# A change to a kernel

A Trainium2 kernel in Tile. Each change is traced through the code before it is run; then its result is given, and at the end why.

## The inputs

From the reference program:

~~~python
kernel_name = 'mk_metaformer_d2_conv_nchw128_0a6681'
~~~

The reference program's inputs, by name, type and shape:

~~~text
x: float32 [2, 128, 64, 64]
L0_conv_b1_offw: float32 [2, 128, 1, 1]
L0_conv_b1_offb: float32 [2]
L0_conv_b1_modw: float32 [1, 128, 1, 1]
L0_conv_b1_modb: float32 [1]
L0_conv_b1_regw: float32 [256, 128, 1, 1]
L0_conv_b1_gng: float32 [256]
L0_conv_b1_gnb: float32 [256]
L0_conv_b2_offw: float32 [2, 128, 1, 1]
L0_conv_b2_offb: float32 [2]
L0_conv_b2_modw: float32 [1, 128, 1, 1]
L0_conv_b2_modb: float32 [1]
L0_conv_b2_regw: float32 [256, 128, 1, 1]
L0_conv_b2_gng: float32 [256]
L0_conv_b2_gnb: float32 [256]
L0_conv_b3_offw: float32 [18, 128, 3, 3]
L0_conv_b3_offb: float32 [18]
L0_conv_b3_modw: float32 [9, 128, 3, 3]
L0_conv_b3_modb: float32 [9]
L0_conv_b3_regw: float32 [256, 128, 3, 3]
L0_conv_b3_gng: float32 [256]
L0_conv_b3_gnb: float32 [256]
L0_conv_b4_offw: float32 [98, 128, 7, 7]
L0_conv_b4_offb: float32 [98]
L0_conv_b4_modw: float32 [49, 128, 7, 7]
L0_conv_b4_modb: float32 [49]
L0_conv_b4_regw: float32 [256, 128, 7, 7]
L0_conv_b4_gng: float32 [256]
L0_conv_b4_gnb: float32 [256]
L0_conv_pool_w: float32 [256, 128, 1, 1]
L0_conv_pool_gng: float32 [256]
L0_conv_pool_gnb: float32 [256]
L0_conv_fuse_w: float32 [128, 1280, 1, 1]
L0_conv_fuse_gng: float32 [128]
L0_conv_fuse_gnb: float32 [128]
L0_ffn_router_w: float32 [128, 8]
L0_ffn_router_b: float32 [8]
L0_ffn_expert_w: float32 [8, 128, 128]
L0_ffn_expert_b: float32 [8, 128]
L1_conv_in_proj_w: float32 [512, 128]
L1_conv_dwconv_w: float32 [512, 1, 5, 5]
L1_conv_conv1d_w: float32 [256, 1, 4]
L1_conv_conv1d_b: float32 [256]
L1_conv_x_proj_w: float32 [40, 256]
L1_conv_dt_proj_w: float32 [256, 8]
L1_conv_dt_proj_b: float32 [256]
L1_conv_A_log: float32 [256, 16]
L1_conv_D: float32 [256]
L1_conv_out_proj_w: float32 [128, 256]
L1_conv_ca_fc1_w: float32 [16, 256]
L1_conv_ca_fc2_w: float32 [256, 16]
L1_conv_sa_conv_w: float32 [1, 2, 7]
L1_ffn_gate_w: float32 [64, 128]
L1_ffn_gate_b: float32 [64]
L1_ffn_weight1: float32 [64, 129, 512]
L1_ffn_weight2: float32 [64, 513, 128]
~~~

## The kernel

This version passes the check below. Parts that the changes do not touch are left out, as marked.

~~~python
import functools
from collections import deque
from contextlib import ExitStack
import concourse.bass as bass
import concourse.tile as tile
from concourse import mybir
from concourse._compat import with_exitstack
F32 = mybir.dt.float32
I32 = mybir.dt.int32
AF = mybir.ActivationFunctionType
ALU = mybir.AluOpType
AX = mybir.AxisListType
PSUM = bass.MemoryType.PSUM
ET = mybir.EngineType
DRAM = bass.MemoryType.DRAM
P = 128
B = 2
C = 128
H = W = 64
N = H * W
NT = N // P
GT = 4
OT = 2
HT = 30
NG = NT // GT
BRANCH = [(1, 0), (1, 0), (3, 1), (7, 3)]
TAPS = [(j, ky, kx, p) for j, (k, p) in enumerate(BRANCH) for ky in range(k) for kx in range(k)]
NTAP = len(TAPS)
FIRST = [0, 1, 2, 11]
NO = 3 * NTAP
RS = 10
TW = H + 3
E0 = 8
E1 = 64
HID = 512
DS = 16
LC = 512
CONV_TAPS = [(ky, kx) for ky in range(7) for kx in range(7)]
RING = [(ky, kx) for ky, kx in CONV_TAPS if 2 <= ky <= 4 and 2 <= kx <= 4 and (ky, kx) != (3, 3)]
OUTER = [(ky, kx) for ky, kx in CONV_TAPS if not (2 <= ky <= 4 and 2 <= kx <= 4)]
LINEAR = (-0.41456760816817084, 0.9999999999999997)
SQUARES = [
# ... lines 43 to 47 left out
class Env:
    def __init__(self, tc, ctx, d):
        self.tc, self.nc, self.d = tc, tc.nc, d
        cp = ctx.enter_context(tc.tile_pool(name="const", bufs=1))
        nc = self.nc
        self.ident = cp.tile([P, P], F32, name="ident")
        nc.sync.dma_start(out=self.ident, in_=d["c_ident"])
        self.gm16 = cp.tile([P, P], F32, name="gm16")
        nc.sync.dma_start(out=self.gm16, in_=d["c_gm16"])
        self.gm8 = cp.tile([P, P], F32, name="gm8")
        nc.sync.dma_start(out=self.gm8, in_=d["c_gm8"])
        self.zero = cp.tile([P, 1024], F32, name="zero")
        nc.vector.memset(self.zero, 0.0)
def rstd_of(nc, out, var, eps):
    nc.vector.tensor_scalar(out, var, eps, None, ALU.add)
    nc.scalar.activation(out, out, AF.Sqrt)
    nc.vector.reciprocal(out, out)
def token_norm_gen(env, pool, tag, src, dst, eps):
    nc = env.nc
    st = pool.tile([P, GT, 6], F32, name=tag + "_st", tag=tag + "_st")
    mv = pool.tile([P, GT, 2], F32, name=tag + "_mv", tag=tag + "_mv")
    rs = pool.tile([P, GT], F32, name=tag + "_rs", tag=tag + "_rs")
# ... lines 70 to 80 left out
def token_norm(*args):
    for _ in token_norm_gen(*args):
        pass
def transpose4(nc, ident, ps, srcs):
    for j, s in enumerate(srcs):
        nc.tensor.transpose(ps[:, j, :], s, ident)
def group_coefs_gen(env, pool, pp, mv, gamma, beta, gm, k, eps, tag):
    nc = env.nc
    new = lambda t: pool.tile([P, k], F32, name=f"{tag}_{t}", tag=f"{tag}_{t}")
    m, v, mg, d, sc, sh = (new(t) for t in ("m", "v", "mg", "d", "sc", "sh"))
    ps = pp.tile([P, 2, k], F32, name=tag + "_ps", tag="m")
    nc.vector.tensor_copy(m, mv[:, :, 0])
    nc.tensor.matmul(ps[:, 0, :], gm, m, start=True, stop=True)
    yield
    nc.vector.tensor_copy(mg, ps[:, 0, :])
    nc.vector.tensor_tensor(d, m, mg, ALU.subtract)
    nc.vector.tensor_tensor(d, d, d, ALU.mult)
    nc.vector.tensor_tensor(d, d, mv[:, :, 1], ALU.add)
    nc.tensor.matmul(ps[:, 1, :], gm, d, start=True, stop=True)
    yield
    nc.vector.tensor_copy(v, ps[:, 1, :])
    rstd_of(nc, v, v, eps)
    yield
# ... lines 104 to 108 left out
    def __init__(self):
        self.todo = deque()
    def add(self, *gens):
        self.todo.extend(gens)
    def step(self):
        while self.todo:
            try:
                next(self.todo[0])
                return
            except StopIteration:
                self.todo.popleft()
    def drain(self):
        while self.todo:
            self.step()
def mixed(gens, n):
    todo, live = deque(gens), deque()
    while todo or live:
        if todo and len(live) < n:
            live.append(todo.popleft())
        gen = live.popleft()
        try:
            next(gen)
            live.append(gen)
            yield
        except StopIteration:
            pass
def together(gens, n):
    for _ in mixed(gens, n):
        pass
class L0Conv:
    def __init__(self, env, ctx, x1):
        tc, nc, d = env.tc, env.nc, env.d
        self.env, self.x1 = env, x1
        pool = lambda name, bufs, **kw: ctx.enter_context(tc.tile_pool(name=name, bufs=bufs, **kw))
        wp = pool("l0w", 1)
        self.dp = pool("l0d", 1, space=DRAM)
        self.gn = wp.tile([P, 2, 10], F32, name="gn")
        self.gnf = wp.tile([P, 2], F32, name="gnf")
        self.stats = [wp.tile([P, 8, NG, 6], F32, name=f"stats{b}") for b in range(B)]
        self.xm = [wp.tile([P, 1], F32, name=f"xm{b}") for b in range(B)]
        self.table = [self.dp.tile([TW * TW, 4 * C], F32, name=f"table{b}", tag=f"table{b}") for b in range(B)]
        self.yd = [self.dp.tile([8, P, N], F32, name=f"yd{b}", tag=f"yd{b}") for b in range(B)]
        self.xp = [self.dp.tile([P, H + 6, W + 6], F32, name=f"xp{b}", tag=f"xp{b}") for b in range(B)]
        self.fd = [self.dp.tile([P, N], F32, name=f"fd{b}", tag=f"fd{b}") for b in range(B)]
        dram = lambda name, shape, dt: self.dp.tile(shape, dt, name=name, tag=name)
# ... lines 154 to 156 left out
    def open_offsets(self, pool):
        wp = pool("l0a", 1)
        self.wcen = wp.tile([P, NO], F32, name="wcen")
        self.wring = wp.tile([P, 8, 174], F32, name="wring")
        self.wout = wp.tile([P, 40, 147], F32, name="wout")
        self.obias = wp.tile([P, NO], F32, name="obias")
        self.base = wp.tile([P, OT, 2 * NTAP], F32, name="base")
        self.ring = wp.tile([P, 7, RS + 1, W], F32, name="ring")
        self.padc = [wp.tile([P, 8, W + 6], F32, name=f"padc{i}") for i in range(2)]
        self.xsum = wp.tile([P, NG], F32, name="xsum")
        self.sp = pool("l0n", 1)
        self.op = pool("l0o", 1)
    def load_weights(self):
        nc, d = self.env.nc, self.env.d
        nc.scalar.dma_start(out=self.wcen, in_=d["wcen"])
        nc.scalar.dma_start(out=self.wring, in_=d["wring"])
        nc.scalar.dma_start(out=self.wout, in_=d["wout"])
        nc.scalar.dma_start(out=self.obias, in_=d["obias"].partition_broadcast(P))
        nc.scalar.dma_start(out=self.base, in_=d["c_base"])
        nc.scalar.dma_start(out=self.gn, in_=d["gn"])
        nc.scalar.dma_start(out=self.gnf, in_=d["gnf"])
        nc.scalar.dma_start(out=self.regw, in_=d["regw"])
# ... lines 179 to 192 left out
    def norm(self, b, pp, tag):
        for g in range(NG):
            yield from self.norm_group(b, g, self.sp, pp, tag)
        yield from self.norm_end(b)
    def norm_group(self, b, g, sp, pp, tag):
# ... lines 198 to 200 left out
        xc = sp.tile([P, 512], F32, name="xc")
        nc.sync.dma_start(out=xc, in_=env.d["x"][b, :, g * 512 : (g + 1) * 512])
        yield
        pt = pp.tile([P, GT, P], F32, name="nrm_pt", tag=tag)
        transpose4(nc, env.ident, pt, [xc[:, j * P : (j + 1) * P] for j in range(GT)])
        xn = sp.tile([P, GT, C], F32, name="xn")
# ... lines 207 to 209 left out
        pb = pp.tile([P, GT, P], F32, name="pad_pt", tag=tag)
# ... lines 211 to 225 left out
    def norm_end(self, b):
        nc = self.env.nc
        xm = self.xm[b]
        nc.vector.tensor_reduce(xm, self.xsum, AX.X, ALU.add)
        nc.vector.tensor_scalar(xm, xm, 1.0 / N, None, ALU.mult)
        self.normed.add(b)
        yield
    def offset_stream(self, runs):
        nc = self.env.nc
        chain = iter(())
        for b, g, dst in runs:
# ... lines 237 to 243 left out
            for k in range(GT):
# ... lines 245 to 255 left out
                if k % OT == 0:
                    raw = self.op.tile([P, OT, NO], F32, name="raw")
                nc.vector.tensor_tensor(raw[:, k % OT, :], self.po, self.obias, ALU.add)
                yield
                if k % OT == OT - 1:
                    for _ in chain:
                        yield
                    o = slice(k - OT + 1, k + 1)
                    store = (b, g, idx, w4) if dst is None and k == GT - 1 else None
                    chain = self.corners(g * GT + k - OT + 1, raw, idx[:, o, :], w4[:, o, :, :], store)
        for _ in chain:
            yield
    def rows(self, b, y0, n):
        stage = self.sp.tile([P, 8, W + 6], F32, name="stage", bufs=1)
        self.env.nc.sync.dma_start(out=stage[:, :n, :], in_=self.xp[b][:, y0 : y0 + n, :])
        return stage
    def to_ring(self, stage, s, n):
        nc = self.env.nc
        for kx in range(7):
            nc.scalar.copy(self.ring[:, kx, s : s + n, :], stage[:, :n, kx : kx + W])
        if s == 0 and n == 2:
            nc.scalar.copy(self.ring[:, :, RS, :], self.ring[:, :, 0, :])
    def products(self, r0):
        nc = self.env.nc
        po = self.po = self.p_f.tile([P, NO], F32, name="po")
        def win(ky, kx):
            s = (r0 + ky) % RS
            return self.ring[:, kx, s : s + 2, :].rearrange("p y x -> p (y x)")
# ... lines 284 to 291 left out
    def corners(self, t0, raw, idx, w4, store):
        nc, sp = self.env.nc, self.op
        yxm = sp.tile([P, 3, OT, NTAP], F32, name="yxm")
        for i, (k, _) in enumerate(BRANCH):
            o, n = 3 * FIRST[i], k * k
            for s in range(3):
# ... lines 298 to 302 left out
                elif s == 1:
                    nc.vector.tensor_tensor(dst, bs, src, ALU.add)
                else:
                    nc.scalar.activation(dst, src, AF.Sigmoid)
            if i % 2:
# ... lines 308 to 311 left out
        ii = sp.tile([P, n], I32, name="ii")
        fl = sp.tile([P, n], F32, name="fl")
        up = sp.tile([P, n], F32, name="up")
        fr = sp.tile([P, n], F32, name="fr")
# ... lines 316 to 326 left out
        wy = sp.tile([P, 2, n], F32, name="wy")
# ... lines 328 to 330 left out
        row = sp.tile([P, n], F32, name="row")
        nc.vector.tensor_scalar(row, fl[:, 0:n], float(TW), float(2 * TW + 2), ALU.mult, ALU.add)
        nc.vector.tensor_tensor(idx.rearrange("p j t -> p (j t)"), row, fl[:, n:], ALU.add)
        yield
        wf = w4.rearrange("p j t q -> p (j t) q")
        for q in range(4):
            wx = (fr if q % 2 else up)[:, n:]
            nc.vector.tensor_tensor(wf[:, :, q], wy[:, q // 2, :], wx, ALU.mult)
            if q % 2:
                yield
        if store:
            b, g, idx, w4 = store
            nc.sync.dma_start(out=self.idxd[b, g], in_=idx)
            nc.sync.dma_start(out=self.w4d[b, g], in_=w4)
        yield
    def new_group(self, pool):
        w4 = pool.tile([P, GT, NTAP, 4], F32, name="w4")
        idx = pool.tile([P, GT, NTAP], I32, name="idx")
        return idx, w4
    def load_group(self, b, g):
        nc = self.env.nc
        idx, w4 = self.new_group(self.ip)
        nc.sync.dma_start(out=idx, in_=self.idxd[b, g])
        nc.sync.dma_start(out=w4, in_=self.w4d[b, g])
        return idx, w4
    def run(self, build, after):
        env, tc, nc = self.env, self.env.tc, self.env.nc
        pools = lambda ctx: lambda name, bufs, **kw: ctx.enter_context(tc.tile_pool(name=name, bufs=bufs, **kw))
        with ExitStack() as ctx:
            pool = pools(ctx)
            self.regw = pool("l0rw", 1).tile([P, NTAP, 256], F32, name="regw")
            self.ip = pool("l0i", 2)
            self.vp = pool("l0v", 4)
            self.stp = pool("l0s", 2)
            first = ctx.enter_context(ExitStack())
            self.open_offsets(pools(first))
            for i in range(2):
                nc.vector.memset(self.padc[i], 0.0)
            self.zero_table(0)
            with (
                tc.tile_pool(name="nrm", bufs=3) as sp,
                tc.tile_pool(name="nrmp", bufs=4, space=PSUM) as pp,
            ):
                together([self.norm_group(0, g, sp, pp, "nrm") for g in range(NG)], 3)
            self.load_weights()
            self.zero_table(1)
            for _ in self.norm_end(0):
                pass
            self.p_w = pool("l0pw", 1, space=PSUM)
            self.p_r = pool("l0pr", 1, space=PSUM)
            self.p_t = pool("l0pt", 1, space=PSUM)
            self.p_o = pool("l0py", 2, space=PSUM)
            psum = ctx.enter_context(ExitStack())
            self.p_m = pools(psum)("l0pm", 1, space=PSUM)
            self.p_f = pools(psum)("l0po", 1, space=PSUM)
            cur = self.new_group(self.ip)
            for _ in self.offset_stream([(0, 0, cur)]):
                pass
            conv, rest = Side(), Side()
            self.late = None
            rest.add(self.norm(1, self.p_m, "misc"), build)
            ahead = {}
            def runs():
                for g in range(1, NG):
                    ahead[g] = self.new_group(self.ip)
                    yield 0, g, ahead[g]
                    yield 1, g - 1, None
                yield 1, NG - 1, None
            conv.add(self.offset_stream(runs()))
            for g in range(NG):
                self.sample(0, g, *cur, conv, rest, 2)
                cur = ahead.get(g + 1)
            conv.drain()
            rest.drain()
            psum.close()
            first.close()
            side = ctx.enter_context(tc.tile_pool(name="l0ps", bufs=2, space=PSUM))
            rest.add(after(0, side))
            cur = self.load_group(1, 0)
            for g in range(NG):
                nxt = self.load_group(1, g + 1) if g + 1 < NG else None
                self.sample(1, g, *cur, conv, rest, 1)
                cur = nxt
            self.late()
            rest.drain()
    def sample(self, b, g, idx, w4, conv, rest, pace):
        env, nc = self.env, self.env.nc
        pw = None
        for br, (k, _) in enumerate(BRANCH):
            for t in range(FIRST[br], FIRST[br] + k * k):
                tw = t % HT
                if tw == 0:
                    pw = self.p_w.tile([P, GT, HT, 4], F32, name="pw")
                    nc.vector.tensor_copy(pw, w4[:, :, t : t + HT, :])
                v = self.vp.tile([P, GT, 4 * C], F32, name="v")
                for j in range(GT):
                    nc.gpsimd.indirect_dma_start(
                        out=v[:, j, :],
                        out_offset=None,
                        in_=self.table[b],
                        in_offset=bass.IndirectOffsetOnAxis(ap=idx[:, j, t : t + 1], axis=0),
                    )
                v4 = v.rearrange("p j (q c) -> p j q c", q=4)
                w = lambda q: pw[:, :, tw, q : q + 2].unsqueeze(3).to_broadcast([P, GT, 2, C])
                low = self.p_r.tile([P, GT, 2, C], F32, name="low")
                up = v4[:, :, 0:2, :]
                nc.vector.tensor_tensor(low, v4[:, :, 2:4, :], w(2), ALU.mult)
                nc.vector.tensor_tensor(up, up, w(0), ALU.mult)
                nc.vector.tensor_tensor(up, up, low, ALU.add)
                conv.step()
                for _ in range(pace):
                    rest.step()
                if self.late:
                    self.late()
                pt = self.p_t.tile([P, GT, P], F32, name="pst")
                for j in range(GT):
                    for q in range(2):
                        nc.tensor.matmul(
                            pt[:, j, :],
                            v4[:, j, q, :],
                            env.ident,
                            is_transpose=True,
                            start=j == 0 and q == 0,
                            stop=j == GT - 1 and q == 1,
                        )
                st = self.stp.tile([P, 512], F32, name="st")
                nc.scalar.copy(st, pt.rearrange("p j t -> p (j t)"))
                self.late = functools.partial(self.product, b, g, br, t, st)
    def product(self, b, g, br, t, st):
        nc = self.env.nc
        first, last = t == FIRST[br], t == FIRST[br] + BRANCH[br][0] ** 2 - 1
        if first:
            self.out = [self.p_o.tile([P, 512], F32, name="out") for _ in range(2)]
        for half in range(2):
            nc.tensor.matmul(
                self.out[half], self.regw[:, t, half * P : (half + 1) * P], st, start=first, stop=last
            )
        if last:
            for half in range(2):
                r = 2 * br + half
                ys = self.stp.tile([P, 512], F32, name="ys")
                nc.scalar.copy(ys, self.out[half])
                nc.vector.bn_stats(self.stats[b][:, r, g, :], ys)
                nc.sync.dma_start(out=self.yd[b][r, :, g * 512 : (g + 1) * 512], in_=ys)
    def finish(self, b, fp, sp, pp, cs):
        env, nc, d = self.env, self.env.nc, self.env.d
        x1, stats, xm = self.x1[b], self.stats[b], self.xm[b]
        ps = lambda shape, name: pp.tile(shape, F32, name=name, tag="m")
        fw = fp.tile([P, 10, C], F32, name="fw")
        pw = fp.tile([P, 256], F32, name="pwl")
        nc.sync.dma_start(out=fw, in_=d["fuse_w"])
        nc.sync.dma_start(out=pw, in_=d["pool_w"])
        mv = fp.tile([P, 10, 2], F32, name="mv")
        for i in range(8):
            nc.vector.bn_aggr(mv[:, i, :], stats[:, i, :, :])
            if i % 4 == 3:
                yield
        nc.vector.memset(mv[:, 8:10, 1], 0.0)
        px = ps([P, 2], "px")
        for half in range(2):
            nc.tensor.matmul(px[:, half : half + 1], pw[:, half * P : (half + 1) * P], xm, start=True, stop=True)
        nc.vector.tensor_copy(mv[:, 8:10, 0], px)
        yield
        coefs = group_coefs_gen(env, fp, pp, mv, self.gn[:, 0, :], self.gn[:, 1, :], env.gm16, 10, 1e-5, "ga")
        sc, sh = yield from coefs
        x5 = fp.tile([P, 2], F32, name="x5")
        nc.vector.tensor_tensor(x5, mv[:, 8:10, 0], sc[:, 8:10], ALU.mult)
        nc.vector.tensor_tensor(x5, x5, sh[:, 8:10], ALU.add)
        nc.vector.tensor_scalar(x5, x5, 0.0, None, ALU.max)
        yield
        pf = ps([P, 1], "pf")
        for half in range(2):
            nc.tensor.matmul(pf, fw[:, 8 + half, :], x5[:, half : half + 1], start=half == 0, stop=half == 1)
        fv = fp.tile([P, 1], F32, name="fv")
        nc.vector.tensor_copy(fv, pf)
        yield
        nk = N // cs
        fst = fp.tile([P, nk, 6], F32, name="fst")
        for g in range(nk):
            cut = slice(g * cs, (g + 1) * cs)
            yc = sp.tile([P, 8, cs], F32, name="yc")
            nc.sync.dma_start(out=yc, in_=self.yd[b][:, :, cut].rearrange("r p t -> p r t"))
            yield
            po = ps([P, cs], "pfo")
            for i in range(10):
                if i >= 2:
                    nc.tensor.matmul(po, fw[:, i - 2, :], yc[:, i - 2, :], start=i == 2, stop=i == 9)
                if i < 8:
                    nc.scalar.activation(
                        yc[:, i, :], yc[:, i, :], AF.Relu, bias=sh[:, i : i + 1], scale=sc[:, i : i + 1]
                    )
                if i % 2:
                    yield
            fa = sp.tile([P, 512], F32, name="fa")
            nc.scalar.activation(fa[:, :cs], po, AF.Identity, bias=fv)
            nc.vector.bn_stats(fst[:, g, :], fa[:, :cs])
            nc.sync.dma_start(out=self.fd[b][:, cut], in_=fa[:, :cs])
        yield
        fmv = fp.tile([P, 1, 2], F32, name="fmv")
        nc.vector.bn_aggr(fmv[:, 0, :], fst)
        coefs = group_coefs_gen(env, fp, pp, fmv, self.gnf[:, 0:1], self.gnf[:, 1:2], env.gm8, 1, 1e-5, "gf")
        sc, sh = yield from coefs
        for g in range(NG):
            cut = slice(g * 512, (g + 1) * 512)
            xc = sp.tile([P, 512], F32, name="xr")
            nc.sync.dma_start(out=xc, in_=d["x"][b, :, cut])
            fa = sp.tile([P, 512], F32, name="fa")
            nc.sync.dma_start(out=fa, in_=self.fd[b][:, cut])
            yield
            nc.scalar.activation(fa, fa, AF.Relu, bias=sh, scale=sc)
            nc.vector.tensor_tensor(xc, fa, xc, ALU.add)
            nc.sync.dma_start(out=x1[:, cut], in_=xc)
            yield
class L0Ffn:
    def __init__(self, env, dp, wp, gp):
        nc, d = env.nc, env.d
        self.env, self.dp, self.gp = env, dp, gp
        self.rw = wp.tile([P, E0], F32, name="rw")
        self.rb = wp.tile([P, E0], F32, name="rb")
        self.ew = wp.tile([P, E0 * C], F32, name="ew")
        self.eb = wp.tile([E0, C], F32, name="eb")
        self.tri = wp.tile([P, E0, E0], F32, name="tri")
        nc.sync.dma_start(out=self.rw, in_=d["router_w"])
        nc.sync.dma_start(out=self.rb, in_=d["router_b"].partition_broadcast(P))
        nc.sync.dma_start(out=self.ew, in_=d["expert_w"])
        nc.sync.dma_start(out=self.eb, in_=d["expert_b"].rearrange("o (e c) -> (o e) c", c=C))
        nc.sync.dma_start(out=self.tri, in_=d["c_tri"].partition_broadcast(P))
    def group(self, b, g, x1, x2, sp, pp):
        env, nc = self.env, self.env.nc
        bank = lambda shape, name: pp.tile(shape, F32, name=name, tag="m")
        xt = sp.tile([P, GT, C], F32, name="xt")
        xc = sp.tile([P, GT, P], F32, name="xc")
        nc.sync.dma_start(out=xc.rearrange("p j t -> p (j t)"), in_=x1[:, g * 512 : (g + 1) * 512])
        yield
# ... lines 565 to 568 left out
        xn = sp.tile([P, GT, C], F32, name="xn")
# ... lines 570 to 572 left out
        xnt = sp.tile([P, GT, P], F32, name="xnt")
# ... lines 574 to 579 left out
        lg = sp.tile([P, GT, E0], F32, name="lg")
        nc.vector.tensor_tensor(lg, pl, self.rb.unsqueeze(1).to_broadcast([P, GT, E0]), ALU.add)
        s1 = sp.tile([P, GT], F32, name="s1")
# ... lines 583 to 591 left out
        gt = sp.tile(big, F32, name="gt")
        eq = sp.tile(big, F32, name="eq")
# ... lines 594 to 598 left out
        rank = sp.tile([P, GT, E0], F32, name="rank")
        nc.vector.tensor_reduce(rank, gt, AX.X, ALU.add)
        yield
        gate = sp.tile([P, GT, E0], F32, name="gate")
# ... lines 603 to 610 left out
        gtr = sp.tile([E0, GT, P], F32, name="gtr")
        nc.scalar.copy(gtr, pg)
        gd = self.dp.tile([E0, 512], F32, name=f"gd{b}_{g}", tag=f"gd{b}_{g}")
        nc.sync.dma_start(out=gd, in_=gtr.rearrange("e j t -> e (j t)"))
        gb = sp.tile([P, E0, 512], F32, name="gb")
# ... lines 616 to 639 left out
PH, PW = 8, 6
KP = (PH + 4) * (PW + 4)
NI, NJ = H // PH, (W + PW - 1) // PW
NPATCH = NI * NJ
NPOS = PH * PW
CG = 64
TB = 1
BCB = 6
def view(ap, offset, dims):
    return bass.AP(ap.tensor, ap.offset + offset, [list(ap.ap[0])] + [list(x) for x in dims])
# ... lines 650 to 668 left out
class L1Conv:
    def __init__(self, env, dp, wp, x2, x3):
        nc, d = env.nc, env.d
        self.env, self.dp, self.x2, self.x3 = env, dp, x2, x3
        self.pos = dp.tile([512 // CG, KP, NPOS, CG], F32, name="pos")
        def load(name, shape, src=None):
            t = wp.tile(shape, F32, name="w_" + name)
            nc.sync.dma_start(out=t, in_=d[name] if src is None else src)
            return t
        self.wp = wp
# ... lines 679 to 684 left out
        self.fc1 = wp.tile([CG, 4, 16], F32, name="fc1")
# ... lines 686 to 689 left out
        self.sqb = wp.tile([P, len(SQUARES)], F32, name="sqb")
        for i, (_, t, _) in enumerate(SQUARES):
# ... lines 692 to 694 left out
        self.xsd = [self.dp.tile([256, 3 + N], F32, name=f"xsd{b}", tag=f"xsd{b}") for b in range(B)]
        self.zsd = [self.dp.tile([256, N], F32, name=f"zsd{b}", tag=f"zsd{b}") for b in range(B)]
        self.att = [self.dp.tile([2, N + 6], F32, name=f"att{b}", tag=f"att{b}") for b in range(B)]
        self.sad = [self.dp.tile([1, N], F32, name=f"sad{b}", tag=f"sad{b}") for b in range(B)]
        self.w1 = [wp.tile([P, 2, 4], F32, name=f"w1_{b}") for b in range(B)]
# ... lines 700 to 705 left out
    def convs(self, b, sp, pp, both):
        env, nc, d = self.env, self.env.nc, self.env.d
        bank = lambda shape, name: pp.tile(shape, F32, name=name, tag="m")
        count = [0]
        def evict(out, in_):
            count[0] += 1
            if both and count[0] % 2:
                nc.vector.tensor_copy(out, in_)
            else:
                nc.scalar.copy(out, in_)
        ipw = sp.tile([P, 512], F32, name="ipw", bufs=1)
        nc.sync.dma_start(out=ipw, in_=d["in_proj_w"])
        hs = sp.tile([P, NJ, H + 4, PW + 4], F32, name="hs", bufs=1)
# ... lines 719 to 725 left out
        amp = sp.tile([CG, 4, 2], F32, name="amp", bufs=1)
        zst = sp.tile([NPATCH, 2, 4, NPOS], F32, name="zst", bufs=1)
        for o in range(512 // CG):
            tm = sp.tile([KP, NPOS, CG], F32, name="tm", bufs=TB)
            nc.sync.dma_start(out=tm, in_=self.pos[o])
            X = sp.tile([KP, CG, NPATCH], F32, name="X", bufs=1)
            for p0 in range(0, NPATCH, 8):
                ps = bank([KP, 8, CG], "ps1")
                for k in range(8):
                    i, j = divmod(p0 + k, NJ)
                    nc.tensor.matmul(
                        ps[:, k, :],
                        hs[:, j, PH * i : PH * i + PH + 4, :].rearrange("p y x -> p (y x)"),
                        ipw[:, o * CG : (o + 1) * CG],
                        start=True,
                        stop=True,
                    )
                evict(X[:, :, p0 : p0 + 8], ps.rearrange("p k c -> p c k"))
                yield
            yield
            Y = sp.tile([NPATCH, NPOS, CG], F32, name="Y", bufs=1)
            for c0 in range(0, CG, 8):
                ps = bank([NPATCH, 8, NPOS], "ps2")
                for c in range(8):
                    nc.tensor.matmul(
                        ps[:, c, :], X[:, c0 + c, :], tm[:, :, c0 + c], start=True, stop=True
                    )
                evict(Y[:, :, c0 : c0 + 8], ps.rearrange("p c s -> p s c"))
                yield
            yield
            x_half = o < 4
            if x_half:
                st = sp.tile([CG, 2, PH], F32, name="st8", bufs=1)
            for py in range(PH):
                img = sp.tile([CG, NI, W], F32, name="img", tag="io", bufs=3)
                for x0, nx in ((0, 4), (4, 2)):
                    ps = bank([CG, nx, NPATCH], "ps3")
                    for x in range(nx):
                        nc.tensor.transpose(ps[:, x, :], Y[:, py * PW + x0 + x, :], env.ident[:NPATCH, :NPATCH])
                    nj = NJ if x0 + nx <= W - PW * (NJ - 1) else NJ - 1
                    evict(
                        view(img, x0, [(W, NI), (PW, nj), (1, nx)]),
                        ps.rearrange("p x (i j) -> p i j x", j=NJ)[:, :, 0:nj, :],
                    )
                ch = slice((o % 4) * CG, (o % 4 + 1) * CG)
                to = self.xsd[b][ch, 3:] if x_half else self.zsd[b][ch, :]
                nc.sync.dma_start(
                    out=to.rearrange("c (i y x) -> c y i x", y=PH, x=W)[:, py, :, :], in_=img
# ... lines 774 to 779 left out
            if x_half:
                nc.vector.tensor_reduce(amp[:, o, 0:1], st[:, 0, :], AX.X, ALU.add)
                nc.vector.tensor_reduce(amp[:, o, 1:2], st[:, 1, :], AX.X, ALU.max)
                nc.vector.tensor_scalar(amp[:, o, 0:1], amp[:, o, 0:1], 1.0 / N, None, ALU.mult)
            else:
                nc.vector.tensor_reduce(zst[:, 0, o - 4, :], Y, AX.X, ALU.add)
                yield
# ... lines 787 to 791 left out
    def strips(self, b, g, hs, sp, bank, evict):
        env, nc = self.env, self.env.nc
        hn = sp.tile([P, GT, C], F32, name="hn", tag="io", bufs=3)
# ... lines 795 to 808 left out
    def channel_attention(self, b, amp, sp, bank):
        nc = self.env.nc
        one = lambda shape, name: sp.tile(shape, F32, name=name, bufs=1)
# ... lines 812 to 826 left out
    def position_attention(self, b, zst, sp, bank):
        nc = self.env.nc
        zz = sp.tile([NPATCH, 2, NPOS], F32, name="zz", bufs=1)
# ... lines 830 to 844 left out
        for g in range(NG):
            row = sp.tile([1, 512], F32, name="row", tag="io", bufs=3)
            sh = sp.tile([14, 512], F32, name="sh14", tag="io", bufs=3)
# ... lines 848 to 851 left out
                )
            pa = bank([1, 512], "pa")
            nc.tensor.matmul(pa, self.saw, sh, start=True, stop=True)
            nc.scalar.activation(row, pa, AF.Sigmoid)
            nc.sync.dma_start(out=self.sad[b][:, g * 512 : (g + 1) * 512], in_=row)
            yield
    def prepare(self, b, k, sp, pp, res):
        env, nc = self.env, self.env.nc
        l0 = k * LC
        bank = lambda shape, name: pp.tile(shape, F32, name=name, tag="m")
        wk = lambda name: sp.tile([P, 2, LC], F32, name=name, tag="wk", bufs=4)
        xc = sp.tile([P, 2, LC + 3], F32, name="xc", bufs=1)
        nc.sync.dma_start(
            out=xc, in_=self.xsd[b].rearrange("(h p) l -> p h l", p=P)[:, :, l0 : l0 + LC + 3]
        )
        zz = sp.tile([P, 2, LC], F32, name="zc")
        nc.sync.dma_start(out=zz, in_=self.zsd[b].rearrange("(h p) l -> p h l", p=P)[:, :, l0 : l0 + LC])
        xr = sp.tile([P, GT, C], F32, name="xr")
        nc.sync.dma_start(out=xr, in_=self.x2[b][:, k * GT : (k + 1) * GT, :])
        sa = sp.tile([P, LC], F32, name="sab", bufs=1)
        nc.sync.dma_start(out=sa, in_=self.sad[b][0, l0 : l0 + LC].partition_broadcast(P))
        yield
        xs = sp.tile([P, 2, LC], F32, name="xs")
        for half in range(2):
            u = xs[:, half, :]
            nc.scalar.activation(
                u, xc[:, half, 0:LC], AF.Identity, scale=self.w1[b][:, half, 0:1], bias=self.c1b[:, half : half + 1]
            )
            yield
            for t in range(1, 4):
                nc.vector.scalar_tensor_tensor(
                    u, xc[:, half, t : t + LC], self.w1[b][:, half, t : t + 1], u, ALU.mult, ALU.add
                )
                if t % 2:
                    yield
        nc.gpsimd.tensor_tensor(zz, zz, sa.unsqueeze(1).to_broadcast([P, 2, LC]), ALU.mult)
        yield
        yield
        s1, s2 = wk("sg1"), wk("sg2")
        nc.scalar.activation(s1, xs, AF.Sigmoid)
        nc.scalar.activation(s2, zz, AF.Sigmoid)
        yield
        nc.gpsimd.tensor_tensor(xs, xs, s1, ALU.mult)
        yield
        nc.gpsimd.tensor_tensor(zz, zz, s2, ALU.mult)
        yield
        px = bank([40, LC], "px")
        for half in range(2):
            nc.tensor.matmul(px, self.xpw[:, half, :], xs[:, half, :], start=half == 0, stop=half == 1)
        xd = sp.tile([40, LC], F32, name="xd", bufs=1)
        nc.scalar.copy(xd, px)
        bc = self.dp.tile([DS, 2, LC], F32, name=f"bc{b}_{k}", tag=f"bc{b}_{k}")
        for s in range(2):
            nc.sync.dma_start(out=bc[:, s, :], in_=xd[8 + s * DS : 8 + (s + 1) * DS, :])
        res.update(bc=bc)
        yield
        v = wk("v")
        for half in range(2):
            pd = bank([P, LC], "pd")
            nc.tensor.matmul(pd, self.dtw[:, half * P : (half + 1) * P], xd[0:8, :], start=True, stop=True)
            nc.scalar.activation(v[:, half, :], pd, AF.Identity, bias=self.dtb[:, half : half + 1])
            yield
        e, q = wk("e"), wk("q")
        nc.scalar.activation(e, v, AF.Abs)
        nc.scalar.activation(e, e, AF.Exp, scale=-1.0)
        yield
        nc.vector.tensor_scalar(q, e, LINEAR[0], LINEAR[1], ALU.mult, ALU.add)
        nc.vector.tensor_tensor(q, q, e, ALU.mult)
        for i, (sc, _, add) in enumerate(SQUARES):
            t = wk("t")
            nc.scalar.activation(t, e, AF.Square, bias=self.sqb[:, i : i + 1], scale=sc)
            nc.vector.scalar_tensor_tensor(q, t, add, q, ALU.add, ALU.mult)
            yield
        dl = sp.tile([P, 2, LC], F32, name="delta")
        nc.vector.scalar_tensor_tensor(dl, v, 0.0, q, ALU.max, ALU.add)
        yield
        du = sp.tile([P, 2, LC], F32, name="du")
        nc.gpsimd.tensor_tensor(du, dl, xs, ALU.mult)
        res.update(xs=xs, zz=zz, dl=dl, du=du, xr=xr)
        yield
    def scan(self, b, sp, ps, pp, nxt, rest, pace):
        env, nc = self.env, self.env.nc
        state = sp.tile([P, 2, DS], F32, name="state", bufs=1)
        nc.vector.memset(state, 0.0)
        gen, res = nxt(b, 0)
        for _ in gen:
            pass
        NK = N // LC
        units = [(k, n, half) for k in range(NK) for n in range(DS) for half in range(2)]
        pieces, das, bcb, tail = {0: res}, {}, {}, iter(())
        def decay(u):
            if u < len(units):
                k, n, half = units[u]
                das[u] = ps.tile([P, LC], F32, name="da")
                dl = pieces[k]["dl"][:, half, :]
                nc.scalar.activation(das[u], dl, AF.Exp, scale=self.A[:, half, n : n + 1])
        def fetch(i):
            k, n = divmod(i, DS)
            if k < NK and i not in bcb:
                bcb[i] = sp.tile([P, 2, LC], F32, name="bcb", bufs=BCB)
                nc.sync.dma_start(out=bcb[i], in_=pieces[k]["bc"][n].partition_broadcast(P))
        for i in range(BCB - 2):
            fetch(i)
        decay(0)
        decay(1)
        side = Side()
        for u, (k, n, half) in enumerate(units):
            now, i = pieces[k], u // 2
            if n == 0 and half == 0:
                gen, res = nxt(b, k + 1)
                pieces[k + 1] = res
                side.add(tail, gen)
                py = [ps.tile([P, LC], F32, name=f"py{h}", tag=f"py{h}", bufs=1) for h in range(2)]
            if half == 0:
                fetch(i + BCB - 2)
            bc = bcb[i]
            db = sp.tile([P, LC], F32, name="db")
            nc.gpsimd.tensor_tensor(db, now["du"][:, half, :], bc[:, 0, :], ALU.mult)
            s = ps.tile([P, LC], F32, name="s")
            nc.vector.tensor_tensor_scan(s, das.pop(u), db, state[:, half, n : n + 1], ALU.mult, ALU.add)
            if n == DS - 2:
                side.drain()
            decay(u + 2)
            nc.scalar.copy(state[:, half, n : n + 1], s[:, LC - 1 : LC])
            sc = sp.tile([P, LC], F32, name="sc")
            nc.vector.tensor_tensor(sc, s, bc[:, 1, :], ALU.mult)
            nc.tensor.matmul(py[half], env.ident, sc, start=n == 0, stop=n == DS - 1)
            side.step()
            for _ in range(pace):
                rest.step()
            if n == DS - 1 and half == 1:
                xs, zz = now["xs"], now["zz"]
                for h in range(2):
                    y = xs[:, h, :]
                    nc.vector.scalar_tensor_tensor(y, y, self.D[:, h : h + 1], py[h], ALU.mult, ALU.add)
                nc.gpsimd.tensor_tensor(xs, xs, zz, ALU.mult)
                tail = self.project(b, k, xs, now["xr"], pp)
        for _ in tail:
            pass
    def project(self, b, k, ys, xr, pp):
        nc = self.env.nc
        yield
        po = pp.tile([P, GT, P], F32, name="po", tag="m")
        for j in range(GT):
            for half in range(2):
                nc.tensor.matmul(
                    po[:, j, :],
                    ys[:, half, j * P : (j + 1) * P],
                    self.ow[:, half, :],
                    start=half == 0,
                    stop=half == 1,
                )
        yield
        nc.vector.tensor_tensor(xr, xr, po, ALU.add)
        nc.sync.dma_start(out=self.x3[b][:, k * GT : (k + 1) * GT, :], in_=xr)
        yield
    def run(self, after):
        tc = self.env.tc
        def nxt(b, k):
            res = {}
            if k == N // LC:
                return iter(()), res
            return self.prepare(b, k, self.sp, self.pp, res), res
        with (
            tc.tile_pool(name="scs", bufs=2) as sp,
            tc.tile_pool(name="scp", bufs=2, space=PSUM) as ps,
            tc.tile_pool(name="scm", bufs=2, space=PSUM) as pp,
        ):
            self.sp, self.pp = sp, pp
            self.dtw = sp.tile([8, 256], F32, name="dtw", bufs=1)
            self.ow = sp.tile([P, 2, P], F32, name="ow", bufs=1)
            self.env.nc.sync.dma_start(out=self.dtw, in_=self.env.d["dt_proj_w"])
            self.env.nc.sync.dma_start(out=self.ow, in_=self.env.d["out_proj_w"])
            rest = Side()
            rest.add(after(pp))
            self.scan(0, sp, ps, pp, nxt, rest, 2)
            rest.drain()
            self.scan(1, sp, ps, pp, nxt, rest, 0)
def l1_ffn(env, x3, out):
    tc, nc, d = env.tc, env.nc, env.d
    with ExitStack() as ctx:
        wp = ctx.enter_context(tc.tile_pool(name="f1w", bufs=1))
        G = wp.tile([P, N], F32, name="G")
        x3, x3d = [wp.tile([P, NT, C], F32, name=f"x3{b}") for b in range(B)], x3
        for g in range(NG):
            for b in range(B):
                cut = slice(g * GT, (g + 1) * GT)
                nc.sync.dma_start(out=x3[b][:, cut, :], in_=x3d[b][:, cut, :])
        xn = [wp.tile([P, NT, C], F32, name=f"xn{b}") for b in range(B)]
        pooled = wp.tile([P, B, E1], F32, name="pooled")
        w1b = wp.tile([E1, HID], F32, name="w1b")
        nc.scalar.dma_start(out=w1b, in_=d["weight1"][:, C, :])
        w2b = wp.tile([P, C], F32, name="w2b")
        for b in range(B):
            nc.scalar.dma_start(out=w2b[b * E1 : (b + 1) * E1, :], in_=d["weight2"][:, HID, :])
        with (
            tc.tile_pool(name="f1r", bufs=1) as rp,
            tc.tile_pool(name="f1s", bufs=2) as sp,
            tc.tile_pool(name="f1p", bufs=2, space=PSUM) as pp,
            tc.tile_pool(name="f1q", bufs=1, space=PSUM) as pq,
        ):
            gw = rp.tile([P, B, B, E1], F32, name="gw")
            nc.vector.memset(gw, 0.0)
            for b in range(B):
                nc.sync.dma_start(out=gw[:, b, b, :], in_=d["gate_w"])
            gb = rp.tile([P, 1], F32, name="gb")
            for b in range(B):
                nc.sync.dma_start(out=gb[b * E1 : (b + 1) * E1, :], in_=d["gate_b"])
            lg = rp.tile([P, N], F32, name="lg")
            for g in range(NG):
                pl = pp.tile([P, 512], F32, name="pl")
                for b in range(B):
                    dst = xn[b][:, g * GT : (g + 1) * GT, :]
                    token_norm(env, sp, "n3", x3[b][:, g * GT : (g + 1) * GT, :], dst, 1e-5)
                    pb = pp.tile([P, GT, P], F32, name="pb")
                    transpose4(nc, env.ident, pb, [dst[:, j, :] for j in range(GT)])
                    xnt = sp.tile([P, 512], F32, name="xnt")
                    nc.scalar.copy(xnt, pb.rearrange("p j t -> p (j t)"))
                    nc.tensor.matmul(
                        pl, gw[:, b, :, :].rearrange("p k e -> p (k e)"), xnt, start=b == 0, stop=b == B - 1
                    )
                nc.scalar.activation(lg[:, g * 512 : (g + 1) * 512], pl, AF.Identity, bias=gb)
            m8 = rp.tile([P, 8], F32, name="m8")
            s1 = rp.tile([P, 1], F32, name="s1")
            nc.vector.tensor_reduce(s1, lg, AX.X, ALU.max)
            nc.vector.tensor_scalar(lg, lg, s1, None, ALU.subtract)
            nc.scalar.activation(lg, lg, AF.Exp)
            nc.vector.tensor_reduce(s1, lg, AX.X, ALU.add)
            nc.vector.reciprocal(s1, s1)
            nc.vector.tensor_scalar(lg, lg, s1, None, ALU.mult)
            nc.vector.max(out=m8, in_=lg)
            nc.vector.match_replace(out=G, in_to_replace=m8, in_values=lg, imm_value=0.0)
            nc.vector.tensor_tensor(G, lg, G, ALU.subtract)
            pd = [pq.tile([P, E1], F32, name=f"pd{b}") for b in range(B)]
            for g in range(NG):
                pt = pp.tile([P, GT, P], F32, name="pgt", tag="pb")
                transpose4(nc, env.ident, pt, [G[:, (g * GT + j) * P : (g * GT + j + 1) * P] for j in range(GT)])
                gt = sp.tile([P, GT, P], F32, name="gt")
                nc.scalar.copy(gt, pt)
                for j in range(GT):
                    t = g * GT + j
                    for b in range(B):
                        nc.tensor.matmul(
                            pd[b], xn[b][:, t, :], gt[:, j, b * E1 : (b + 1) * E1], start=t == 0, stop=t == NT - 1
                        )
            for b in range(B):
                nc.vector.tensor_copy(pooled[:, b, :], pd[b])
        EC = 4
        NHC = HID // P
        ob = [wp.tile([P, P], F32, name=f"ob{b}") for b in range(B)]
        with (
            tc.tile_pool(name="f1h", bufs=1) as hp,
            tc.tile_pool(name="f1e", bufs=3) as ep,
            tc.tile_pool(name="f1hp", bufs=1, space=PSUM) as pp,
        ):
            pb = pp.tile([P, NHC, E1], F32, name="pb1")
            for hc in range(NHC):
                nc.tensor.transpose(pb[:, hc, :], w1b[:, hc * P : (hc + 1) * P], env.ident[:E1, :E1])
            hb = hp.tile([P, NHC, E1], F32, name="hb")
            nc.scalar.copy(hb, pb)
            ph = pp.tile([P, E1, NHC, B], F32, name="ph")
            for e0 in range(0, E1, EC):
                w1 = ep.tile([P, EC, HID], F32, name="w1")
# ... lines 1115 to 1124 left out
            hs = hp.tile([P, E1, NHC, B], F32, name="hs")
# ... lines 1126 to 1129 left out
            po = pp.tile([P, B, E1], F32, name="po")
            for e0 in range(0, E1, EC):
                w2 = ep.tile([P, EC, NHC, C], F32, name="w2")
# ... lines 1133 to 1145 left out
            ot = hp.tile([P, B * E1], F32, name="ot")
            nc.vector.tensor_copy(ot, po.rearrange("p b e -> p (b e)"))
            pq = pp.tile([P, P], F32, name="pq")
# ... lines 1149 to 1153 left out
        with (
            tc.tile_pool(name="f1o", bufs=3) as sp,
            tc.tile_pool(name="f1op", bufs=4, space=PSUM) as pp,
        ):
            for b in range(B):
                for g in range(NG):
                    px = pp.tile([P, GT, P], F32, name="px")
# ... lines 1161 to 1166 left out
                    so = sp.tile([P, 512], F32, name="so")
# ... lines 1168 to 1170 left out
def metaformer_kernel(ctx: ExitStack, tc: tile.TileContext, d: dict, out: bass.AP):
    env = Env(tc, ctx, d)
    dp = ctx.enter_context(tc.tile_pool(name="x", bufs=1, space=DRAM))
    tile_d = lambda shape, name: [dp.tile(shape, F32, name=f"{name}{b}", tag=f"{name}{b}") for b in range(B)]
    x1 = tile_d([P, N], "x1_")
    x2, x3 = tile_d([P, NT, C], "x2_"), tile_d([P, NT, C], "x3_")
    keep = ctx.enter_context(tc.tile_pool(name="keep", bufs=1))
    with tc.manual_schedule(engines={ET.PE, ET.DVE, ET.Activation, ET.Pool, ET.SP}), ExitStack() as l0:
        mixer = L1Conv(env, dp, keep, x2, x3)
        def after(b, pp):
            first = b == 0
            with tc.tile_pool(name=f"fin{b}", bufs=1) as sp:
                yield from conv.finish(b, sp, sp, pp, 256)
            with tc.tile_pool(name=f"f0w{b}", bufs=1) as wp, tc.tile_pool(name=f"f0s{b}", bufs=2) as sp:
                ffn = L0Ffn(env, dp, wp, 0 if first else E0 // 2)
                yield from mixed([ffn.group(b, g, x1[b], x2[b], sp, pp) for g in range(NG)], 2)
            with tc.tile_pool(name=f"cv{b}", bufs=2) as sp:
                yield from mixer.convs(b, sp, pp, False)
        conv = L0Conv(env, l0, x1)
        conv.run(position_matrices(env, mixer.pos), after)
        mixer.run(functools.partial(after, 1))
    l1_ffn(env, x3, out)
# ... lines 1193 to 1197 left out
    for j, (k, _) in enumerate(BRANCH):
# ... lines 1199 to 1246 left out
    for t, (_, ky, kx, pad) in enumerate(TAPS):
# ... lines 1248 to 1252 left out
def kernel(**inputs):
# ... lines 1254 to 1259 left out
    d = {
        k[3:]: nc.dram_tensor(k, v.shape, _mybir.dt.from_np(v.dtype), kind="ExternalInput").ap()
        for k, v in arrays.items()
    }
    out = nc.dram_tensor("out_dram", (B, C, N), F32, kind="ExternalOutput").ap()
# ... lines 1265 to 1269 left out
~~~

## The check

Each version is built for the chip and then run in the instruction-level simulator with its race detector on. The run must end, and the outputs must be finite and agree with the reference within bounds. A version can fail by a data race, a semaphore race, a deadlock, NaN or inf, wrong values, a read of memory that it has not written, or a refusal by the build. The simulator fills memory that was never written with NaN and refuses most reads of bytes that still belong to an earlier tile. Tile gives a tile its slot at its first write; tiles of one tag take their slots in the order in which the code first writes them, while other ready work may be reordered; a deadlock over slots is found when the kernel is built. The race detector takes semaphore waits and drains, with what follows from them, as order. Queue order serves between TensorE's matmuls and transposes, except in the row-tile case below; on another engine it does not order a compute instruction's write after an earlier compute instruction's read, whatever the distance. It also counts as data races, when nothing orders them, two engines on one PSUM bank and 32-partition quadrant, reads included; two matmuls from different row tiles of one tiling mode into one bank and quadrant; and two Pool instructions in which different Q7 cores both read or both write the same 16 partitions, the cores being counted from each operand's start partition. A wait on an engine's compute instruction covers its earlier compute instructions. Most reads of SBUF or PSUM bytes last written under another tensor's name are refused, padding included.

## Change 1, to the kernel above

~~~diff
--- before.py
+++ after.py
@@ -409,7 +409,7 @@
             cur = self.load_group(1, 0)
             for g in range(NG):
                 nxt = self.load_group(1, g + 1) if g + 1 < NG else None
-                self.sample(1, g, *cur, conv, rest, 1)
+                self.sample(1, g, *cur, conv, rest, 2 if g < 2 else 1)
                 cur = nxt
             self.late()
             rest.drain()
@@ -481,6 +481,8 @@
         nc.sync.dma_start(out=fw, in_=d["fuse_w"])
         nc.sync.dma_start(out=pw, in_=d["pool_w"])
         mv = fp.tile([P, 10, 2], F32, name="mv")
+        for _ in range(4):
+            yield
         for i in range(8):
             nc.vector.bn_aggr(mv[:, i, :], stats[:, i, :, :])
             if i % 4 == 3:
@@ -929,7 +931,7 @@
         nc.gpsimd.tensor_tensor(du, dl, xs, ALU.mult)
         res.update(xs=xs, zz=zz, dl=dl, du=du, xr=xr)
         yield
-    def scan(self, b, sp, ps, pp, nxt, rest, pace):
+    def scan(self, b, sp, ps, pp, nxt, rest):
         env, nc = self.env, self.env.nc
         state = sp.tile([P, 2, DS], F32, name="state", bufs=1)
         nc.vector.memset(state, 0.0)
@@ -977,7 +979,7 @@
             nc.vector.tensor_tensor(sc, s, bc[:, 1, :], ALU.mult)
             nc.tensor.matmul(py[half], env.ident, sc, start=n == 0, stop=n == DS - 1)
             side.step()
-            for _ in range(pace):
+            for _ in range(3 if k < 2 else 2):
                 rest.step()
             if n == DS - 1 and half == 1:
                 xs, zz = now["xs"], now["zz"]
@@ -1024,9 +1026,9 @@
             self.env.nc.sync.dma_start(out=self.ow, in_=self.env.d["out_proj_w"])
             rest = Side()
             rest.add(after(pp))
-            self.scan(0, sp, ps, pp, nxt, rest, 2)
+            self.scan(0, sp, ps, pp, nxt, rest)
             rest.drain()
-            self.scan(1, sp, ps, pp, nxt, rest, 0)
+            self.scan(1, sp, ps, pp, nxt, rest)
 def l1_ffn(env, x3, out):
     tc, nc, d = env.tc, env.nc, env.d
     with ExitStack() as ctx:
~~~

### Trace

1. The hunks, in the diff's order.
 - `L0Conv.run`: `sample(1, g, ...)` gets pace 2 for g = 0, 1 and pace 1 after. This alters how `after(0, side)` interleaves with the taps. It touches the `l0ps` tag "m", `stats[0]` and `yd[0]`.
 - `finish`: four bare `yield`s go between the tile `mv` and the first `bn_aggr`. No buffer is added.
 - `scan`: the parameter `pace` goes; the loop becomes `range(3 if k < 2 else 2)`. This touches the interleaving of `after(1, pp)` with the scan, on `scm` tag "m".
 - `L1Conv.run`: both `scan` calls lose their last argument.

2. Signatures. The definition is now `scan(self, b, sp, ps, pp, nxt, rest)`, and the calls pass 0 or 1, `sp, ps, pp, nxt, rest`, six values for six parameters. In the body `k` comes from `for u, (k, n, half) in enumerate(units)`; `decay` and `fetch` bind their own local `k`. The name is therefore sound. No other use of `pace` remains in `scan`.

3. Does the faster pace let `finish(0)` read statistics before they are written? In `sample`, `rest.step()` comes before `self.late()`, and the product of image 0's last tap (g = 7, t = 59) is still in `self.late` when `sample(1, 0, ...)` starts. That product is `last`, so it writes `stats[0][:, 6, 7, :]` and `[:, 7, 7, :]`, and `yd[0][6..7]`. At pace 1 without the new yields, trip 1 would do `bn_aggr` for i = 0..3, then `late()`, and i = 4..7 would follow in trip 2.

4. Now by hand with the change. `rest` was drained before `rest.add(after(0, side))`, so `finish` is at its front. Trip 1 step 1: loads of `fw`, `pw`, stop at new yield 1. Step 2: stop at yield 2. Then `late()` emits `bn_stats` for r = 6, 7 and the `yd` stores. Trip 2: yields 3 and 4. Trip 3: step 1 does i = 0..3, step 2 does i = 4..7. All `bn_aggr` instructions therefore come after the writes in program order, and Tile records the true dependency. Without the four yields, pace 2 would read r = 6, 7 too early; the yields close it with two trips' margin.

5. `yd[0]` is read in `nc.sync.dma_start(out=yc, in_=self.yd[b][:, :, cut]...)`, later still than step 4's aggregation, so the DRAM writes precede it and are tracked. For b = 1 the `self.late()` after the sample loop emits the last product before `mixer.run`, so `finish(1)` has every input.

6. Middle and last trips of `sample(1)`: 60 taps per group give 120 steps each for g = 0, 1, then 60. `conv` is drained, and the `l0ps` pool serves only `rest`, so a tile of tag "m" there sees the same order among its own users. The matmuls of `product` go to `l0py`, the transposes to `l0pt`: other banks. Pools inside `after` open and close in the same sequence. Any steps that remain would run in `rest.drain()`.

7. Can slots of `scm` tag "m" (2) deadlock in `scan(0)`? Holders across yields: `group_coefs_gen`'s `ps` (two yields), `finish`'s `pfo` (from i = 2 to the activation, four yields), and `project`'s `po` (one `side.step`). `prepare` fills and reads `px` and `pd` within a step. `side` runs one generator at a time, so `finish` holds one and `project` one: two of two, each freed by instructions needing no third tile. `convs` evicts `ps1`, `ps2`, `ps3` in the step that fills them.

8. The FFN phase: `group` is left out in part, so what each of two mixed groups holds across yields is not shown. Alignment can be compared. `finish(1)` takes about 130 steps (16 chunks of six yields, 8 of two, plus heads). Projects start at units 32, 64, 96, ...: formerly steps 64, 128, 192, 256; now 96, 192, 256, 320, with the generator four yields behind. So they land near old positions, shifted by four. Nothing printed gives a third simultaneous holder.

9. Data between `rest` and `scan(0)`: `after(1)` writes `xsd[1]`, `zsd[1]`, `sad[1]`, `w1[1]`, `x2[1]`; the scan reads index 0 of each and writes `x3[0]`. They are disjoint. `rest.drain()` before `scan(1, ...)` completes the emission of image 1's producers, and in `scan(1)` the extra `rest.step()` calls find `todo` empty.

10. Weighing. The riskiest access is `bn_aggr` on `stats[0]` rows 6 and 7, closed by `for _ in range(4): yield` holding it until after trip 1's `self.late()`. A residual doubt is slot alignment in the unseen lines of `group`. A pass is expected.

Verdict before the run: it passes the check (chance of passing: 90 in 100).

### Result

The version passed the check.

## Why change 1 passed

A near version read memory that it had not written, or went out of bounds:

~~~text
RuntimeError: Attempt to read data for sbuf tensor stats0_137 (id: 24) accessed memory that's partially uninitialized
~~~

From that version to this one:

~~~diff
--- before.py
+++ after.py
@@ -482,4 +482,6 @@
         nc.sync.dma_start(out=pw, in_=d["pool_w"])
         mv = fp.tile([P, 10, 2], F32, name="mv")
+        for _ in range(4):
+            yield
         for i in range(8):
             nc.vector.bn_aggr(mv[:, i, :], stats[:, i, :, :])
~~~

The place closest to breaking is `stats[0]` rows 6 and 7. When `sample(1, 0, ...)` begins, the last product of image 0 (g = 7, t = 59) still waits in `self.late`; it alone writes `stats[0][:, 6, 7, :]` and `[:, 7, 7, :]`. In each trip `rest.step()` runs before `self.late()`, and `2 if g < 2 else 1` gives two steps in trip 1.

In the near version, step 1 of trip 1 emits `bn_aggr` for i = 0..3 and step 2 emits i = 4..7, all before `late()`. Likely i = 6 is the first to read the missing g = 7 part. The message fits: `stats0_137` is "partially uninitialized", since the parts g = 0..6 of those rows were written. The message does not name the instruction.

Here `for _ in range(4): yield` uses up trips 1 and 2. `late()` issues both `bn_stats` in trip 1, and the `bn_aggr` calls come in trip 3. Tile then orders the read after the write.

In the passing kernel pace 1 protected the same lines: i = 4..7 came only in trip 2.

The rule comes from the code and the message: Tile orders a read after writes that the program has already traced, and cannot wait for a writer traced later.

On a chip. No chip run of this version is shown, and a pass in the simulator leaves that open.

The trace in hindsight. Steps 3 and 4 decided it: they placed the pending product, the step order and the two trips of margin correctly, and named the near version's failure before it was shown. Step 8 is false in "So they land near old positions, shifted by four": less four, the new starts are 92, 188, 252, 316; the last three lie four from the old 192, 256, 320, but 92 lies 28 from the nearest old start, 64. Step 8 also rested on left-out lines of `group`, and said so. Step 7 covers `convs` without the left-out bank users in `strips` and `channel_attention`. The pass settles the slot doubt for `scm` tag "m" in this build.

To carry over. When a change speeds up a generator interleaved with deferred work such as `self.late`, replay the first trip by hand and check that each reader is emitted after the deferred call that writes its bytes.
